# A change to a kernel

A Trainium2 kernel in Tile for eight cores. Each change is traced through the code before it is run; then its result is given, and at the end why.

## The inputs

From the reference program:

~~~python
kernel_name = 'mk_xattn_ffn_d1_seqx_r4_490dae'
~~~

The reference program's inputs, by name, type and shape, before any split over the cores:

~~~text
x: bfloat16 [2, 1024, 256]
ctx_1024: bfloat16 [2, 77, 256]
L0_xattn_W_attn: bfloat16 [256, 768]
L0_xattn_b_attn: bfloat16 [768]
L0_xattn_W_proj: bfloat16 [256, 256]
L0_xattn_b_proj: bfloat16 [256]
L0_ffn_W_fc: bfloat16 [1024, 256]
L0_ffn_ln_w: bfloat16 [1024]
L0_ffn_ln_b: bfloat16 [1024]
L0_ffn_W_proj: bfloat16 [256, 1024]
~~~

## The kernel

This version passes the check below. Parts that the changes do not touch are left out, as marked.

~~~python
from contextlib import ExitStack
from concourse import bass, mybir
BF = mybir.dt.bfloat16
F32 = mybir.dt.float32
I32 = mybir.dt.int32
AL = mybir.AluOpType
AF = mybir.ActivationFunctionType
AX = mybir.AxisListType
EXT = 80
NK = 9
NEG = -1e30
UNITS = [[[0, 1], [2, 3, 4]], [[0, 1], [2, 3], [4, 5], [6, 7, 8]]]
def input_shard_spec():
    return {"x": ("core_a", None, None), "ctx_1024": ("core_a", None, None)}
def kernel(tc, ins, outs):
    nc = tc.nc
    with ExitStack() as es:
        Kern(tc, nc, ins, outs[0], es).run()
class Kern:
    def __init__(self, tc, nc, ins, out, es):
        self.tc, self.nc, self.ins, self.out = tc, nc, ins, out
        self.cp = es.enter_context(tc.sbuf_pool(name="const", bufs=1))
        self.wk = es.enter_context(tc.sbuf_pool(name="work", bufs=3))
        self.pp = es.enter_context(tc.sbuf_pool(name="pt", bufs=4))
        self.ps_s = es.enter_context(tc.psum_pool(name="ps_s", bufs=3))
        self.ps_a = es.enter_context(tc.psum_pool(name="ps_a", bufs=1))
        self.ps_m = es.enter_context(tc.psum_pool(name="ps_m", bufs=1))
    def ct(self, shape, dt, name):
        return self.cp.tile(shape, dt, name=name)
    def pm(self):
        return self.ps_m.tile([128, 512], F32, name="pm")
    def loads(self):
        nc, ins, ct = self.nc, self.ins, self.ct
# ... lines 34 to 36 left out
        xv = x[0].rearrange("(t p) d -> p t d", p=128)
        def xl(eng, t2):
            eng.dma_start(out=self.xt[:, 2 * t2:2 * t2 + 2, :], in_=xv[:, 2 * t2:2 * t2 + 2, :])
        self.wa = ct([128, 2, 768], BF, "wa")
# ... lines 41 to 43 left out
        self.wTf = ct([128, 2, 1024], BF, "wTf")
        self.wTo = ct([128, 8, 256], BF, "wTo")
        self.wp = ct([128, 4, 256], BF, "wp")
        self.lnr = ct([16, 128], BF, "lnr")
        self.ones_f = ct([1, 2], F32, "ones_f")
        nc.vector.memset(self.ones_f[:], 0.0)
        dmy = ct([1, 2], F32, "dmy")
        nc.scalar.activation(out=dmy[:], in_=self.ones_f[:], func=AF.Exp)
        self.wrm = ct([128, 512], BF, "wrm")
        nc.vector.memset(self.wrm[:], 0.0)
        xl(nc.sync, 0)
        nc.scalar.dma_start(out=self.brow[:], in_=b_attn[0:512].rearrange("(t p) -> t p", p=128))
        xl(nc.sync, 1)
        nc.scalar.dma_start(out=self.ctxs[:], in_=ctx[0])
        nc.sync.dma_start(out=self.wa[:], in_=ins["L0_xattn_W_attn"].rearrange("(k p) c -> p k c", p=128))
        xl(nc.scalar, 2)
        nc.sync.dma_start(out=self.bvv[:], in_=b_attn[512:768].rearrange("(o q c) -> o q c", o=1, q=1).broadcast_to([128, 3, 256]))
        xl(nc.scalar, 3)
        nc.sync.dma_start_transpose(out=self.wTf[:], in_=ins["L0_ffn_W_fc"][:, :])
        nc.sync.dma_start_transpose(out=self.wTo[:], in_=ins["L0_ffn_W_proj"][:, :])
        nc.sync.dma_start(out=self.lnr[0:8, :], in_=ins["L0_ffn_ln_w"].rearrange("(t p) -> t p", p=128))
        nc.sync.dma_start(out=self.lnr[8:16, :], in_=ins["L0_ffn_ln_b"].rearrange("(t p) -> t p", p=128))
        nc.vector.memset(self.wp[:].rearrange("p a b -> p (a b)").bitcast(F32), 0.0)
        wpv = w_proj.rearrange("(g h r) d -> h r g d", g=4, h=4, r=16)
        for h in range(4):
            nc.sync.dma_start(out=self.wp[32 * h:32 * h + 16, :, :], in_=wpv[h])
        nc.sync.dma_start(out=self.wp[16:17, 0, :], in_=ins["L0_xattn_b_proj"].rearrange("(o c) -> o c", o=1))
    def consts(self):
        nc, ct = self.nc, self.ct
        IS = self.IS = ct([128, 160], BF, "IS")
        self.ident = IS[:, 0:128]
        V = self.V = ct([128, NK, 16, 32], BF, "V")
        self.Vi = V[:].rearrange("p k h c -> p (k h c)").bitcast(I32)
        pidx = ct([128, 1], I32, "pidx")
        nc.gpsimd.iota(pidx[:], pattern=[[0, 1]], base=0, channel_multiplier=1)
        nc.gpsimd.memset(IS[:, 0:128], 1.0)
        nc.gpsimd.affine_select(out=IS[:, 0:128], in_=IS[:, 0:128], pattern=[[1, 128]], compare_op=AL.is_equal, fill=0.0, base=0, channel_multiplier=-1)
        xi = ct([128, 212], F32, "xi")
        nc.gpsimd.iota(xi[:].rearrange("p (a b) -> p a b", b=4), pattern=[[1, 53], [0, 4]], base=-21, channel_multiplier=0, allow_small_or_imprecise_dtypes=True)
# ... lines 83 to 94 left out
        self.xnT = ct([128, 2, 1152], BF, "xnT")
        self.KT = ct([128, 2, 1152], BF, "KT")
# ... lines 97 to 102 left out
        self.onesf = ct([128, 1], F32, "onesf")
        nc.vector.memset(self.onesf[:], 1.0)
        self.ones = ct([128, 128], BF, "ones")
# ... lines 106 to 118 left out
    def consts_b(self):
        nc, ct = self.nc, self.ct
        cf, xi, ii = self.cc
        self.pmk = ct([128, 2, 128], BF, "pmk")
        nc.vector.tensor_copy(out=self.pmk[:], in_=cf[:, 2:4].unsqueeze(2).broadcast_to([128, 2, 128]))
        self.R = ct([128, 2, 32], BF, "R")
        nc.vector.tensor_scalar(out=self.R[:], in0=ii[:], scalar1=cf[:, 1:2], scalar2=NEG, op0=AL.is_le, op1=AL.mult)
    def consts2(self):
        nc, ct = self.nc, self.ct
        nc.gpsimd.memset(self.Vi[:, 0:512], 0x3F803F80)
        nc.gpsimd.tensor_copy(out=self.V[:, 0, :, 16:32], in_=self.onec0[:].unsqueeze(1).broadcast_to([128, 16, 16]))
        nc.gpsimd.memset(self.Vi[:, 512:1536], 0x3F803F80)
    def consts3(self):
        nc = self.nc
        nc.vector.tensor_scalar(out=self.bvv[:, 0, :], in0=self.bvv[:, 0, :], scalar1=self.rowm[:, 0:1], scalar2=None, op0=AL.mult)
    def ln_stats(self, tp):
        nc = self.nc
        st = self.wk.tile([128, 2, 6], F32, name="st")
        mv = self.wk.tile([128, 2, 2], F32, name="mv")
# ... lines 138 to 141 left out
        ve = self.wk.tile([128, 2], F32, name="ve")
        nc.vector.tensor_scalar_add(ve[:], mv[:, :, 1], 1e-5)
        rs = self.wk.tile([128, 2], F32, name="rs")
        nc.gpsimd.tensor_tensor(out=rs[:], in0=ve[:], in1=self.mhalf[:], op=AL.pow)
        self.lnd[tp] = (mv, rs)
    def slot(self):
        return self.ps_s.tile([128, 2, 512], F32, name="sps")
    def warm(self, n):
        t = self.pm()
        for _ in range(n):
            self.nc.tensor.matmul(t[:], lhsT=self.wrm[:, 0:128], rhs=self.wrm[:], start=True, stop=True)
    def T1(self, t, pt):
        nc = self.nc
        for hf in range(2):
            nc.tensor.matmul(pt[:, 160 * hf:160 * hf + 160], lhsT=self.xn[t // 2][t % 2][:, 128 * hf:128 * hf + 128], rhs=self.IS[:], start=True, stop=True, skip_group_check=True)
        ptv = pt[:, 0:320].rearrange("p (h c) -> p h c", h=2)
        nc.scalar.copy(out=self.xnT[:, :, EXT + 128 * t:EXT + 128 * t + 128], in_=ptv[:, :, 0:128])
        nc.scalar.copy(out=self.xqT[:, :, 32 * t:32 * t + 32], in_=ptv[:, :, 128:160])
    def ln_norm(self, tp, eng=None):
        mv, rs = self.lnd[tp]
        self.xn[tp] = []
        for q in range(2):
            xn = self.wk.tile([128, 256], BF, name="xn%d" % q)
            (eng or self.nc.vector).tensor_scalar(out=xn[:], in0=self.xt[:, 2 * tp + q, :], scalar1=mv[:, q, 0:1], scalar2=rs[:, q:q + 1], op0=AL.subtract, op1=AL.mult)
            self.xn[tp].append(xn)
    def ln_T(self, tp, split):
        nc = self.nc
        pt = self.slot()
# ... lines 170 to 173 left out
        c0 = EXT + 256 * tp
# ... lines 175 to 180 left out
        nc.scalar.copy(out=self.xqT[:, :, 64 * tp:64 * tp + 64].rearrange("p h (q c) -> p q h c", q=2), in_=ptv[:, :, :, 128:160])
    def k_proj(self, pk, n, hf, eng="act"):
        nc = self.nc
        for kd in range(2):
            nc.tensor.matmul(pk, lhsT=self.wa[:, kd, 256 + 128 * hf:384 + 128 * hf], rhs=self.xnT[:, kd, EXT + 512 * n:EXT + 512 * n + 512], start=(kd == 0), stop=(kd == 1))
        if eng:
            self.k_ev(pk, n, hf, eng)
    def k_ev(self, pk, n, hf, eng):
        nc = self.nc
        o = self.KT[:, hf, EXT + 512 * n:EXT + 512 * n + 512]
        if eng == "act":
            nc.scalar.activation(out=o, in_=pk, func=AF.Identity, bias=self.bcol[:, 2 + hf:3 + hf])
        else:
            nc.vector.tensor_scalar(out=o, in0=pk, scalar1=self.bcol[:, 2 + hf:3 + hf], scalar2=None, op0=AL.add)
    def q_mm(self, pq, n):
        nc = self.nc
        for hf in range(2):
            for kd in range(2):
                nc.tensor.matmul(pq[:, 128 * hf:128 * hf + 128], lhsT=self.wa[:, kd, 128 * hf:128 * hf + 128], rhs=self.xqT[:, kd, 128 * n:128 * n + 128], start=(kd == 0), stop=(kd == 1))
    def q_ev(self, pq, n, hf):
        self.nc.vector.scalar_tensor_tensor(out=self.QT[:, hf, :, 128 * n:128 * n + 128], in0=pq[:, 128 * hf:128 * hf + 128].unsqueeze(1).broadcast_to([128, 2, 128]),
                                            scalar=self.bcol[:, hf:hf + 1], in1=self.pmk[:], op0=AL.add, op1=AL.mult)
    def qk1(self):
        pq = self.pm()
        self.q_mm(pq, 1)
        self.q_ev(pq, 1, 0)
        self.q_ev(pq, 1, 1)
        sl = self.slot()
        self.k_proj(sl[:, 0, :], 1, 0, "dve")
    def k_m(self, n, hf, eng):
        self.k_proj(self.pm()[:], n, hf, eng)
    def v_mm(self, pv, ks):
        nc = self.nc
        for q, k in enumerate(ks):
            o = pv[:, 256 * q:256 * q + 256]
            for kd in range(2):
                nc.tensor.matmul(o, lhsT=self.xnT[:, kd, 128 * k:128 * k + 128], rhs=self.wa[:, kd, 512:768], start=(kd == 0), stop=(kd == 1 and k != 0), skip_group_check=True)
            if k == 0:
                nc.tensor.matmul(o, lhsT=self.IS[0:77, 0:128], rhs=self.ctxs[:], start=False, stop=True, skip_group_check=True)
    def v_ev(self, pv, ks, eng=None):
        n = len(ks)
        b0 = 0 if ks[0] == 0 else 1
        o = self.V[:, ks[0]:ks[0] + n, :, 0:16]
        i = pv[:, 0:256 * n].rearrange("p (t h c) -> p t h c", t=n, h=16)
        bb = self.bvv[:, b0:b0 + n, :].rearrange("p t (h c) -> p t h c", h=16)
        if eng is None:
            self.nc.vector.tensor_tensor(out=o, in0=i, in1=bb, op=AL.add)
        else:
            tmp = self.wk.tile([128, 2, 16, 16], F32, name="vtmp")
            self.nc.scalar.copy(out=tmp[:, 0:n], in_=i)
            self.nc.gpsimd.tensor_tensor(out=o, in0=tmp[:, 0:n], in1=bb, op=AL.add)
    def v_proj(self, ks):
        pv = self.pm()
        self.v_mm(pv, ks)
        self.v_ev(pv, ks)
    def kwin(self, s, k):
        lo, hi = 128 * s, 128 * s + 128
        i0 = 0 if k == 0 else 32 * k - 20
        return max(lo, i0), hi, i0
    def s_unit(self, s, g, ui):
        nc = self.nc
        u = UNITS[s][ui]
        hf = g // 2
        wins = [self.kwin(s, k) for k in u]
        offs, o = [], 0
        for a, b, _ in wins:
            offs.append(o)
            o += 2 * (b - a)
        sps = self.slot()
        for q, k in enumerate(u):
            a, b, i0 = wins[q]
            n = b - a
            ml, mh = max(a, i0), min(b, i0 + 32)
            for pi in range(2):
                r = (2 * g + pi) % 4
                rs_ = slice(32 * r, 32 * r + 32)
                ov = sps[:, pi, offs[q]:offs[q] + 2 * n].rearrange("p (h c) -> p h c", h=2)
                nc.tensor.matmul(ov, lhsT=self.KT[rs_, hf, 128 * k:128 * k + 128], rhs=self.QT[rs_, hf, :, a:b], start=(q == 0), stop=False, skip_group_check=True)
            if mh > ml:
                for pi in range(2):
                    r = (2 * g + pi) % 4
                    rs_ = slice(32 * r, 32 * r + 32)
                    ov = sps[:, pi, offs[q]:offs[q] + 2 * n].rearrange("p (h c) -> p h c", h=2)
                    LLs = self.LL[rs_, 0:128] if k == 0 else self.LL[rs_, 80:208]
                    nc.tensor.matmul(ov[:, :, ml - a:mh - a], lhsT=LLs, rhs=self.R[rs_, :, ml - i0:mh - i0], start=False, stop=False, skip_group_check=True)
        self.su[(s, g, ui)] = (sps, wins, offs, o)
    def exp_unit(self, s, g, ui):
        sps, wins, offs, o = self.su[(s, g, ui)]
        P = self.pp.tile([128, 2, 512], BF, name="P")
        self.nc.scalar.activation(out=P[:, :, 0:o], in_=sps[:, :, 0:o], func=AF.Exp, scale=0.25)
        self.pu[(s, g, ui)] = P
    def pv_unit(self, s, g, ui):
        nc = self.nc
        _, wins, offs, o = self.su[(s, g, ui)]
        P = self.pu[(s, g, ui)]
        u = UNITS[s][ui]
        kl = NK if s else 5
        if ui == 0:
            self.acc[(s, g)] = self.ps_a.tile([128, 512], F32, name="acc")
        acc = self.acc[(s, g)]
# ... lines 281 to 287 left out
    def norm(self, s, g):
        nc = self.nc
        acc = self.acc[(s, g)]
        yq = self.wk.tile([128, 4, 32], F32, name="yq")
        nc.vector.transpose(out=yq[:].rearrange("p b c -> p (b c)"), in_=acc[:, 0:128])
        rec = self.recs[:, s, g, :]
        nc.vector.reciprocal(out=rec, in_=yq[:, :, 16])
        yn = self.wk.tile([128, 4, 32], BF, name="yn")
        nc.vector.tensor_tensor(out=yn[:], in0=yq[:], in1=rec.unsqueeze(2).broadcast_to([128, 4, 32]), op=AL.mult)
        nc.vector.transpose(out=self.yT[:, s, g, :], in_=yn[:].rearrange("p b c -> p (b c)"))
    def wq_abs(self, w, wid):
        wf = w[:].rearrange("p a b -> p (a b)")
        ab = self.ct([128, 2048], BF, "wabs%d" % wid)
        self.nc.vector.tensor_single_scalar(ab[:].bitcast(I32), wf.bitcast(I32), 0x7FFF7FFF, op=AL.bitwise_and)
        return ab
    def wq_gamma(self, ab, wid):
        nc = self.nc
        pg = self.pm()
        for c in range(4):
            nc.tensor.matmul(pg[32 * c:32 * c + 32, :], lhsT=self.ones[:, 0:32], rhs=ab[:, 512 * c:512 * c + 512], start=True, stop=True, tile_position=(0, 32 * c))
        gs = self.ct([128, 1], F32, "gs%d" % wid)
        nc.vector.tensor_reduce(out=gs[:], in_=pg[:], axis=AX.X, op=AL.add)
        return gs
    def wq_thr(self, gs, wid):
        nc = self.nc
        p2 = self.pm()
        nc.tensor.matmul(p2[:, 0:1], lhsT=self.q32[:], rhs=gs[:], start=True, stop=True)
        th = self.ct([128, 2], F32, "th%d" % wid)
        nc.vector.tensor_scalar(out=th[:, 0:1], in0=p2[:, 0:1], scalar1=1.0 / (1024 * 256), scalar2=1e-6, op0=AL.mult, op1=AL.add)
        nc.vector.tensor_single_scalar(th[:, 1:2], th[:, 0:1], -0.5, op=AL.mult)
        nc.vector.tensor_single_scalar(th[:, 0:1], th[:, 0:1], 0.5, op=AL.mult)
        return th
    def wq_tern(self, w, th, wid, out):
        nc = self.nc
        wf = w[:].rearrange("p a b -> p (a b)")
        qa = self.ct([128, 2048], BF, "qa%d" % wid)
        qb = self.ct([128, 2048], BF, "qb%d" % wid)
        nc.vector.tensor_scalar(out=qa[:], in0=wf, scalar1=th[:, 0:1], scalar2=None, op0=AL.is_gt)
        nc.vector.tensor_scalar(out=qb[:], in0=wf, scalar1=th[:, 1:2], scalar2=None, op0=AL.is_lt)
        nc.gpsimd.tensor_tensor(out=out[:].rearrange("p a b -> p (a b)"), in0=qa[:], in1=qb[:], op=AL.subtract)
    def wconst(self):
        nc, ct = self.nc, self.ct
        self.q32 = ct([128, 128], F32, "q32")
        nc.gpsimd.memset(self.q32[:], 1.0 / 32.0)
    def lnw_cols(self):
        nc = self.nc
        pl = self.pm()
        nc.tensor.matmul(pl[:, 0:16], lhsT=self.lnr[:], rhs=self.IS[0:16, 0:16], start=True, stop=True)
        self.lwb = self.ct([128, 16], F32, "lwb")
        nc.vector.tensor_copy(out=self.lwb[:], in_=pl[:, 0:16])
        self.lbr = self.ct([128, 8, 128], BF, "lbr")
        nc.gpsimd.tensor_copy(out=self.lbr[:], in_=self.lwb[:, 8:16].unsqueeze(2).broadcast_to([128, 8, 128]))
    def wpr_scale(self):
        nc = self.nc
        for ht in range(8):
            nc.vector.tensor_scalar(out=self.wpr[:, ht, 0:256], in0=self.wqT[:, ht, :], scalar1=self.lwb[:, ht:ht + 1], scalar2=None, op0=AL.mult)
    def wcol(self, i):
        nc = self.nc
        p = self.pm()
        for ht in range(8):
            l, r = (self.ones[:], self.wpr[:, ht, 0:256]) if i == 0 else (self.lbr[:, ht, :], self.wqT[:, ht, :])
            nc.tensor.matmul(p[:, 0:256], lhsT=l, rhs=r, start=(ht == 0), stop=(ht == 7))
        if i == 0:
            self.cneg = self.ct([128, 256], F32, "cneg")
            nc.vector.tensor_scalar(out=self.cneg[:], in0=p[:, 0:256], scalar1=-1.0, scalar2=None, op0=AL.mult)
        else:
            self.bW = self.ct([128, 256], F32, "bW")
            nc.vector.tensor_copy(out=self.bW[:], in_=p[:, 0:256])
    def post_a(self, s):
        nc = self.nc
        px = self.pm()
        self.px = getattr(self, "px", {})
        self.px[s] = px
        nc.tensor.matmul(px[:, 0:256], lhsT=self.ident, rhs=self.xown[:, s, :], start=True, stop=False, skip_group_check=True)
        for g in range(3):
            nc.tensor.matmul(px[:, 0:256], lhsT=self.yT[:, s, g, :], rhs=self.wp[:, g, :], start=False, stop=False, skip_group_check=True)
    def post_a2(self, s):
        nc = self.nc
        px = self.px[s]
        nc.tensor.matmul(px[:, 0:256], lhsT=self.yT[:, s, 3, :], rhs=self.wp[:, 3, :], start=False, stop=True, skip_group_check=True)
        st = self.wk.tile([128, 6], F32, name="st1")
        nc.vector.bn_stats(out=st[:], in_=px[:, 0:256])
        mv = self.wk.tile([128, 2], F32, name="mv1")
        nc.vector.bn_aggr(out=mv[:], in_=st[:])
        ve = self.wk.tile([128, 1], F32, name="ve1")
        nc.vector.tensor_scalar_add(ve[:], mv[:, 1:2], 1e-5)
        rs = self.wk.tile([128, 1], F32, name="rs1")
        nc.gpsimd.tensor_tensor(out=rs[:], in0=ve[:], in1=self.mhalf[:, 0:1], op=AL.pow)
        self.pa[s] = (mv, rs)
    def post_b(self, s, act):
        nc = self.nc
        px = self.px[s]
        mv, rs = self.pa[s]
        xn = self.wk.tile([128, 256], BF, name="xn1")
        nc.vector.tensor_scalar(out=xn[:], in0=px[:, 0:256], scalar1=mv[:, 0:1], scalar2=rs[:], op0=AL.subtract, op1=AL.mult)
        pt = px
        for hf in range(2):
            nc.tensor.matmul(pt[:, 256 + 128 * hf:384 + 128 * hf], lhsT=xn[:, 128 * hf:128 * hf + 128], rhs=self.ident, start=True, stop=True, skip_group_check=True)
        x2T = self.x2T[s]
        (nc.scalar.copy if act else nc.vector.tensor_copy)(out=x2T[:], in_=pt[:, 256:512].rearrange("p (h c) -> p h c", h=2))
        xb = self.xb[s]
        nc.vector.tensor_tensor(out=xb[:], in0=px[:, 0:256], in1=self.bW[:], op=AL.add)
    def post_c(self, s):
        nc = self.nc
        x2T = self.x2T[s]
        sl = self.slot()
        ph = [sl[:, 0, :], sl[:, 1, :]]
        for hb in range(2):
            for q in range(4):
                ht = hb * 4 + q
                for kd in range(2):
                    nc.tensor.matmul(ph[hb][:, 128 * q:128 * q + 128], lhsT=self.wqf[:, kd, 128 * ht:128 * ht + 128], rhs=x2T[:, kd, :], start=(kd == 0), stop=(kd == 1))
        self.ph[s] = ph
    def post_d(self, s):
        nc = self.nc
        gT = self.gT[s]
        for hb in range(2):
            nc.scalar.activation(out=gT[:, 4 * hb:4 * hb + 4, :], in_=self.ph[s][hb].rearrange("p (a b) -> p a b", a=4), func=AF.Gelu)
    def post_e(self, s):
        nc = self.nc
        gT = self.gT[s]
        pp = self.slot()
        po, pg = pp[:, 0, :], pp[:, 1, :]
        for ht in range(8):
            nc.tensor.matmul(po[:, 0:257], lhsT=gT[:, ht, :], rhs=self.wpr[:, ht, 0:257], start=(ht == 0), stop=(ht == 7))
            nc.tensor.matmul(pg[:, 0:128], lhsT=gT[:, ht, :], rhs=gT[:, ht, :], start=(ht == 0), stop=(ht == 7))
        self.pe_[s] = (po, pg)
    def post_f(self, s, dst):
        nc = self.nc
        po, pg = self.pe_[s]
        xb = self.xb[s]
        mu = self.wk.tile([128, 4], F32, name="mu")
        junk = self.wk.tile([128, 128], F32, name="junk")
        nc.vector.tensor_scalar(out=mu[:, 0:1], in0=po[:, 256:257], scalar1=1.0 / 1024, scalar2=None, op0=AL.mult)
        nc.vector.tensor_tensor(out=mu[:, 2:3], in0=mu[:, 0:1], in1=mu[:, 0:1], op=AL.mult)
        nc.vector.scalar_tensor_tensor(out=junk[:], in0=pg[:, 0:128], scalar=1.0 / 1024, in1=self.ident, op0=AL.mult, op1=AL.mult, accum_out=mu[:, 1:2])
        nc.vector.tensor_scalar(out=mu[:, 3:4], in0=mu[:, 1:2], scalar1=mu[:, 2:3], scalar2=1e-5, op0=AL.subtract, op1=AL.add)
        rs2 = self.wk.tile([128, 1], F32, name="rs2")
        nc.gpsimd.tensor_tensor(out=rs2[:], in0=mu[:, 3:4], in1=self.mhalf[:, 0:1], op=AL.pow)
        t1 = self.wk.tile([128, 256], F32, name="t1")
        nc.vector.scalar_tensor_tensor(out=t1[:], in0=self.cneg[:], scalar=mu[:, 0:1], in1=po[:, 0:256], op0=AL.mult, op1=AL.add)
        nc.vector.scalar_tensor_tensor(out=dst, in0=t1[:], scalar=rs2[:], in1=xb[:], op0=AL.mult, op1=AL.add)
    def guard(self):
        nc = self.nc
        rv = self.recs[:].rearrange("p a b c -> p (a b c)")
        lo = self.wk.tile([128, 32], BF, name="glo")
        ok = self.wk.tile([128, 32], BF, name="gok")
        okc = self.wk.tile([128, 1], F32, name="gokc")
        nc.vector.tensor_scalar(out=lo[:], in0=rv, scalar1=2.0 ** -60, scalar2=None, op0=AL.is_ge)
        nc.vector.scalar_tensor_tensor(out=ok[:], in0=rv, scalar=2.0 ** 60, in1=lo[:], op0=AL.is_le, op1=AL.mult, accum_out=okc[:])
        self.okc = okc
    def guard2(self):
        nc = self.nc
        pg = self.ps_a.tile([128, 512], F32, name="acc")
        nc.tensor.matmul(pg[0:1, 0:1], lhsT=self.okc[:], rhs=self.onesf[:], start=True, stop=True)
        self.gpg = pg
    def guard3(self):
        nc = self.nc
        cnti = self.ct([1, 1], I32, "gcnti")
        nc.vector.tensor_copy(out=cnti[:], in_=self.gpg[0:1, 0:1])
        self.cnti = cnti
    def guard4(self):
        self.gv = self.nc.values_load(self.cnti[0:1, 0:1], min_val=0, max_val=4096)
    def slow(self, outt):
        nc, ct = self.nc, self.ct
        kq = ct([128, 4], F32, "s_kq")
        nc.gpsimd.iota(kq[:], pattern=[[1, 4]], base=80, channel_multiplier=4, allow_small_or_imprecise_dtypes=True)
        lim = ct([128, 2], F32, "s_lim")
        nc.gpsimd.tensor_copy(out=lim[:, 0:1], in_=kq[:, bass.ds(self.j, 1)])
        nc.gpsimd.tensor_single_scalar(lim[:, 1:2], lim[:, 0:1], 512.0, op=AL.add)
        kidx = ct([128, 1152], F32, "s_kidx")
        nc.gpsimd.iota(kidx[:], pattern=[[1, 1152]], base=0, channel_multiplier=0, allow_small_or_imprecise_dtypes=True)
        nc.gpsimd.memset(kidx[:, 77:80], 1e9)
        mask = ct([128, 2, 1152], BF, "s_mask")
        S = ct([128, 1152], F32, "s_S")
        P = ct([128, 1152], BF, "s_P")
        PT = ct([128, 9, 128], BF, "s_PT")
        PTf = PT[:].rearrange("p k q -> p (k q)")
        Y = ct([128, 32, 32], BF, "s_Y")
        sm = ct([128, 4], F32, "s_sm")
        QZ = ct([128, 2, 16, 128], BF, "s_QZ")
        nc.gpsimd.memset(QZ[:], 0.0)
        for i in range(8):
            r = slice(32 * (i % 4), 32 * (i % 4) + 32)
            for s in range(2):
                nc.gpsimd.tensor_copy(out=QZ[r, s, 2 * i:2 * i + 2, :], in_=self.QT[r, i // 4, :, 128 * s:128 * s + 128])
        for s in range(2):
            nc.vector.tensor_scalar(out=mask[:, s, :], in0=kidx[:], scalar1=lim[:, s:s + 1], scalar2=NEG, op0=AL.is_gt, op1=AL.mult)
        with self.tc.For_i(0, 32, 1) as e:
            self.slow_head(e, QZ[:].rearrange("p s e q -> p (s e) q"), mask, S, P, PT, PTf, Y, sm)
        for s in range(2):
            for g in range(4):
                ty = self.ps_a.tile([128, 512], F32, name="acc")
                nc.tensor.matmul(ty[:, 0:128], lhsT=Y[:, 16 * s + 4 * g:16 * s + 4 * g + 4, :].rearrange("p h c -> p (h c)"), rhs=self.ident, start=True, stop=True)
                nc.vector.tensor_copy(out=self.yT[:, s, g, :], in_=ty[:, 0:128])
            self.post_a(s)
            self.post_a2(s)
            self.post_b(s, False)
            self.post_c(s)
            self.post_d(s)
            if s == 0:
                self.post_e(0)
                self.post_f(0, outt)
    def slow_head(self, e, QZ, mask, S, P, PT, PTf, Y, sm):
        nc = self.nc
        sl, pm = self.slot(), self.pm()
        mk = mask[:, bass.ds(e // 16, 1), :].rearrange("p a b -> p (a b)")
        q = QZ[:, bass.ds(e, 1), :].rearrange("p a b -> p (a b)")
        for o, c0, n in ((sl[:, 0, :], 0, 512), (sl[:, 1, :], 512, 512), (pm[:, 0:128], 1024, 128)):
            nc.tensor.matmul(o, lhsT=q, rhs=self.KT[:, bass.ds((e // 8) % 2, 1), c0:c0 + n].rearrange("p a b -> p (a b)"), start=True, stop=True)
        nc.vector.tensor_tensor(out=S[:, 0:1024], in0=sl[:].rearrange("p a b -> p (a b)"), in1=mk[:, 0:1024], op=AL.add)
        nc.vector.tensor_tensor(out=S[:, 1024:1152], in0=pm[:, 0:128], in1=mk[:, 1024:1152], op=AL.add)
        nc.vector.tensor_reduce(out=sm[:, 0:1], in_=S[:], axis=AX.X, op=AL.max)
        nc.vector.tensor_single_scalar(sm[:, 1:2], sm[:, 0:1], -0.25, op=AL.mult)
        nc.scalar.activation(out=P[:], in_=S[:], func=AF.Exp, bias=sm[:, 1:2], scale=0.25)
        st, pt = self.slot(), self.pm()
        for k in range(NK):
            o = st[:, k // 4, 128 * (k % 4):128 * (k % 4) + 128] if k < 8 else pt[:, 0:128]
            nc.tensor.matmul(o, lhsT=P[:, 128 * k:128 * k + 128], rhs=self.ident, start=True, stop=True, skip_group_check=True)
        nc.vector.tensor_copy(out=PTf[:, 0:1024], in_=st[:].rearrange("p a b -> p (a b)"))
        nc.vector.tensor_copy(out=PTf[:, 1024:1152], in_=pt[:, 0:128])
        acc = self.ps_a.tile([128, 512], F32, name="acc")
        for k in range(NK):
            nc.tensor.matmul(acc[:, 0:32], lhsT=PT[:, k, :], rhs=self.V[:, k, bass.ds(e % 16, 1), :].rearrange("p a b -> p (a b)"), start=(k == 0), stop=(k == NK - 1))
        nc.vector.reciprocal(out=sm[:, 2:3], in_=acc[:, 16:17])
        nc.vector.tensor_scalar(out=Y[:, bass.ds(e, 1), :].rearrange("p a b -> p (a b)"), in0=acc[:, 0:32], scalar1=sm[:, 2:3], scalar2=None, op0=AL.mult)
    def run(self):
        tc, nc, ct = self.tc, self.nc, self.ct
        self.lnd, self.su, self.pu, self.xn = {}, {}, {}, {}
        self.pa, self.ph, self.pe_ = {}, {}, {}
        outt = [ct([128, 256], BF, "outt%d" % s) for s in range(2)]
        recv = [ct([128, 8, 256], BF, "recv%d" % s) for s in range(2)]
        self.recs = ct([128, 2, 4, 4], F32, "recs")
        self.x2T = [ct([128, 2, 128], BF, "x2T%d" % s) for s in range(2)]
        self.xb = [ct([128, 256], F32, "xb%d" % s) for s in range(2)]
        self.gT = [ct([128, 8, 128], BF, "gT%d" % s) for s in range(2)]
        self.yT = ct([128, 2, 4, 128], BF, "yT")
        self.xqT = ct([128, 2, 256], BF, "xqT")
        self.QT = ct([128, 2, 2, 256], BF, "QT")
        self.bcol = ct([128, 4], F32, "bcol")
        self.wqf = ct([128, 2, 1024], BF, "wqf")
        self.wqT = ct([128, 8, 256], BF, "wqT")
        self.wpr = ct([128, 8, 258], BF, "wpr")
        self.acc = {}
        self.xown = ct([128, 2, 256], BF, "xown")
        x = self.ins["x"]
        with tc.manual_schedule():
            self.loads()
            self.consts()
            self.warm(11)
            pb = self.ps_a.tile([128, 512], F32, name="acc")
            nc.tensor.matmul(pb[:, 0:4], lhsT=self.brow[:], rhs=self.IS[0:4, 0:4], start=True, stop=True, skip_group_check=True)
            for hf in range(2):
                nc.tensor.matmul(pb[:, 64 + 77 * hf:64 + 77 * hf + 77], lhsT=self.ctxs[:, 128 * hf:128 * hf + 128], rhs=self.IS[0:77, 0:77], start=True, stop=True, skip_group_check=True)
            nc.scalar.copy(out=self.bcol[:], in_=pb[:, 0:4])
            nc.scalar.copy(out=self.KT[:, :, 0:77], in_=pb[:, 64:218].rearrange("p (h c) -> p h c", h=2))
            self.ln_stats(0)
            self.ln_stats(1)
# ... lines 546 to 551 left out
            nc.gpsimd.memset(self.Vi[:, 1536:2304], 0x3F803F80)
            self.ln_T(0, True)
            self.ln_T(1, True)
            pq = self.pm()
            ksl = self.slot()
            self.q_mm(pq, 0)
            self.k_proj(ksl[:, 0, :], 0, 0)
            self.q_ev(pq, 0, 0)
            vsl = self.slot()
            self.v_mm(vsl[:, 0, :], [0, 1])
            self.s_unit(0, 0, 0)
            self.exp_unit(0, 0, 0)
            self.v_mm(vsl[:, 1, :], [2, 3])
            self.ln_norm(2)
            self.q_ev(pq, 0, 1)
            self.consts3()
            self.v_ev(vsl[:, 0, :], [0, 1])
            t4 = self.ps_a.tile([128, 512], F32, name="acc")
            self.T1(4, t4)
            t5 = self.pm()
            self.T1(5, t5)
            kh1 = self.ps_a.tile([128, 512], F32, name="acc")
            self.k_proj(kh1[:], 0, 1, None)
            self.s_unit(0, 0, 1)
            self.k_ev(kh1[:], 0, 1, "act")
            self.exp_unit(0, 0, 1)
            v45 = self.pm()
            self.v_mm(v45, [4, 5])
            self.v_ev(vsl[:, 1, :], [2, 3])
            self.ln_norm(3)
            self.v_ev(v45, [4, 5])
            batches = [[(0, g, 0), (0, g, 1)] for g in range(4)] + [[(1, g, 2 * e), (1, g, 2 * e + 1)] for g in range(4) for e in range(2)]
            fill = {}
            def at(i, f, *a):
                fill.setdefault(i, []).append((f, a))
            def k1():
                sl = self.slot()
                self.k_proj(sl[:, 0, :], 1, 0, None)
                self.k_proj(sl[:, 1, :], 1, 1, None)
                self.k_ev(sl[:, 0, :], 1, 0, "dve")
                self.k_ev(sl[:, 1, :], 1, 1, "act")
            def q1():
                pq = self.pm()
                self.q_mm(pq, 1)
                self.q_ev(pq, 1, 0)
                self.q_ev(pq, 1, 1)
            def v1():
                sl = self.slot()
                self.v_mm(sl[:, 0, :], [6, 7])
                self.v_mm(sl[:, 1, :], [8])
                self.v_ev(sl[:, 0, :], [6, 7])
                self.v_ev(sl[:, 1, :], [8])
            W = {0: self.wTo, 1: self.wTf}
            O = {0: self.wqT, 1: self.wqf}
            ab, gs, th = {}, {}, {}
            def absw(i):
                ab[i] = self.wq_abs(W[i], i)
            def gam(i):
                gs[i] = self.wq_gamma(ab[i], i)
            def thr(i):
                th[i] = self.wq_thr(gs[i], i)
                self.wq_tern(W[i], th[i], i, O[i])
            at(0, self.ln_T, 3, False)
            at(0, absw, 0)
            at(0, self.wconst)
            at(1, k1)
            at(1, gam, 0)
            at(1, absw, 1)
            at(2, q1)
            at(2, v1)
            at(3, thr, 0)
            at(4, gam, 1)
            at(5, thr, 1)
            at(5, lambda: nc.gpsimd.dma_start(out=self.xown[:], in_=x[0].rearrange("(s p u) d -> p s u d", s=2, u=4)[:, :, bass.ds(self.j, 1), :]))
            at(5, lambda: nc.gpsimd.memset(self.wpr[:, :, 256:258], 1.0))
            at(4, self.lnw_cols)
            at(6, self.wpr_scale)
            at(7, self.wcol, 0)
            at(8, self.wcol, 1)
            at(9, self.post_a, 0)
            at(9, self.post_a2, 0)
            at(10, self.post_b, 0, False)
            n = len(batches)
            for b in range(n):
                if b + 1 < n:
# ... lines 637 to 639 left out
                if b == n - 1:
                    self.post_a(1)
                for q in range(2):
                    self.pv_unit(*batches[b][q])
# ... lines 644 to 651 left out
            def store(s):
                for b in range(2):
                    eng = nc.sync if b == 0 else nc.scalar
                    eng.dma_start(out=outv[s, b], in_=recv[s][:, 4 * b:4 * b + 4, :])
            self.post_c(0)
            self.post_d(0)
            self.post_a2(1)
            self.guard()
            self.guard2()
            self.post_e(0)
            self.post_b(1, True)
            self.guard3()
            self.post_c(1)
            self.post_d(1)
            self.post_f(0, outt[0][:])
            self.guard4()
            with tc.If(self.gv < 4096, preferred_fallthrough_block=False):
                self.slow(outt[0][:])
            with tc.collective(replica_groups=[list(range(8))], shared_outs=[recv[0][:], recv[1][:]], sems=2) as cc:
                i0 = cc.remote_dma_broadcast_einops(recv[0][:], outt[0][:], remote_sem=cc.sems[0], repeat="R p f -> S p R f")
                self.post_e(1)
                self.post_f(1, outt[1][:])
                i1 = cc.remote_dma_broadcast_einops(recv[1][:], outt[1][:], remote_sem=cc.sems[1], repeat="R p f -> S p R f")
                cc.wait_inc(cc.sems[0], i0, acquire=[recv[0][:]])
                store(0)
# ... lines 677 to 679 left out
~~~

## The check

Each version is built for the chip and then run in the instruction-level simulator with its race detector on. The run must end, and the outputs must be finite and agree with the reference within bounds. A version can fail by a data race, a semaphore race, a deadlock, NaN or inf, wrong values, a read of memory that it has not written, or a refusal by the build. The simulator fills memory that was never written with NaN and refuses most reads of bytes that still belong to an earlier tile. Tile gives a tile its slot at its first write; tiles of one tag take their slots in the order in which the code first writes them, while other ready work may be reordered; a deadlock over slots is found when the kernel is built.

## Change 1, to the kernel above

~~~diff
--- before.py
+++ after.py
@@ -59,10 +59,10 @@
         xl(nc.scalar, 2)
         nc.sync.dma_start(out=self.bvv[:], in_=b_attn[512:768].rearrange("(o q c) -> o q c", o=1, q=1).broadcast_to([128, 3, 256]))
         xl(nc.scalar, 3)
-        nc.sync.dma_start_transpose(out=self.wTf[:], in_=ins["L0_ffn_W_fc"][:, :])
-        nc.sync.dma_start_transpose(out=self.wTo[:], in_=ins["L0_ffn_W_proj"][:, :])
         nc.sync.dma_start(out=self.lnr[0:8, :], in_=ins["L0_ffn_ln_w"].rearrange("(t p) -> t p", p=128))
         nc.sync.dma_start(out=self.lnr[8:16, :], in_=ins["L0_ffn_ln_b"].rearrange("(t p) -> t p", p=128))
+        nc.sync.dma_start_transpose(out=self.wTo[:], in_=ins["L0_ffn_W_proj"][:, :])
+        nc.sync.dma_start_transpose(out=self.wTf[:], in_=ins["L0_ffn_W_fc"][:, :])
         nc.vector.memset(self.wp[:].rearrange("p a b -> p (a b)").bitcast(F32), 0.0)
         wpv = w_proj.rearrange("(g h r) d -> h r g d", g=4, h=4, r=16)
         for h in range(4):
@@ -192,6 +192,13 @@
             nc.scalar.activation(out=o, in_=pk, func=AF.Identity, bias=self.bcol[:, 2 + hf:3 + hf])
         else:
             nc.vector.tensor_scalar(out=o, in0=pk, scalar1=self.bcol[:, 2 + hf:3 + hf], scalar2=None, op0=AL.add)
+    def k_part(self, pk, n, hf, q):
+        c0 = EXT + 512 * n + 256 * q
+        for kd in range(2):
+            self.nc.tensor.matmul(pk[:, 0:256], lhsT=self.wa[:, kd, 256 + 128 * hf:384 + 128 * hf], rhs=self.xnT[:, kd, c0:c0 + 256], start=(kd == 0), stop=(kd == 1))
+    def k_pev(self, pk, n, hf, q):
+        c0 = EXT + 512 * n + 256 * q
+        self.nc.scalar.activation(out=self.KT[:, hf, c0:c0 + 256], in_=pk[:, 0:256], func=AF.Identity, bias=self.bcol[:, 2 + hf:3 + hf])
     def q_mm(self, pq, n):
         nc = self.nc
         for hf in range(2):
@@ -304,46 +311,39 @@
         nc = self.nc
         pg = self.pm()
         for c in range(4):
-            nc.tensor.matmul(pg[32 * c:32 * c + 32, :], lhsT=self.ones[:, 0:32], rhs=ab[:, 512 * c:512 * c + 512], start=True, stop=True, tile_position=(0, 32 * c))
+            nc.tensor.matmul(pg[:], lhsT=self.ones[:], rhs=ab[:, 512 * c:512 * c + 512], start=(c == 0), stop=(c == 3))
+        return pg
+    def wq_red(self, pg, wid):
+        nc = self.nc
         gs = self.ct([128, 1], F32, "gs%d" % wid)
         nc.vector.tensor_reduce(out=gs[:], in_=pg[:], axis=AX.X, op=AL.add)
-        return gs
-    def wq_thr(self, gs, wid):
-        nc = self.nc
-        p2 = self.pm()
-        nc.tensor.matmul(p2[:, 0:1], lhsT=self.q32[:], rhs=gs[:], start=True, stop=True)
         th = self.ct([128, 2], F32, "th%d" % wid)
-        nc.vector.tensor_scalar(out=th[:, 0:1], in0=p2[:, 0:1], scalar1=1.0 / (1024 * 256), scalar2=1e-6, op0=AL.mult, op1=AL.add)
-        nc.vector.tensor_single_scalar(th[:, 1:2], th[:, 0:1], -0.5, op=AL.mult)
-        nc.vector.tensor_single_scalar(th[:, 0:1], th[:, 0:1], 0.5, op=AL.mult)
+        nc.vector.tensor_scalar(out=th[:, 0:1], in0=gs[:], scalar1=0.5 / (1024 * 256), scalar2=0.5e-6, op0=AL.mult, op1=AL.add)
+        nc.vector.tensor_scalar(out=th[:, 1:2], in0=gs[:], scalar1=-0.5 / (1024 * 256), scalar2=-0.5e-6, op0=AL.mult, op1=AL.add)
         return th
-    def wq_tern(self, w, th, wid, out):
+    def wq_cmp(self, w, th, wid):
         nc = self.nc
         wf = w[:].rearrange("p a b -> p (a b)")
         qa = self.ct([128, 2048], BF, "qa%d" % wid)
         qb = self.ct([128, 2048], BF, "qb%d" % wid)
         nc.vector.tensor_scalar(out=qa[:], in0=wf, scalar1=th[:, 0:1], scalar2=None, op0=AL.is_gt)
         nc.vector.tensor_scalar(out=qb[:], in0=wf, scalar1=th[:, 1:2], scalar2=None, op0=AL.is_lt)
-        nc.gpsimd.tensor_tensor(out=out[:].rearrange("p a b -> p (a b)"), in0=qa[:], in1=qb[:], op=AL.subtract)
-    def wconst(self):
-        nc, ct = self.nc, self.ct
-        self.q32 = ct([128, 128], F32, "q32")
-        nc.gpsimd.memset(self.q32[:], 1.0 / 32.0)
-    def lnw_cols(self):
-        nc = self.nc
-        pl = self.pm()
-        nc.tensor.matmul(pl[:, 0:16], lhsT=self.lnr[:], rhs=self.IS[0:16, 0:16], start=True, stop=True)
+        return qa, qb
+    def wq_sub(self, eng, q, out, lo, hi):
+        eng.tensor_tensor(out=out[:].rearrange("p a b -> p (a b)")[:, lo:hi], in0=q[0][:, lo:hi], in1=q[1][:, lo:hi], op=AL.subtract)
+    def lnw_cols(self, pl):
+        nc = self.nc
+        nc.tensor.matmul(pl, lhsT=self.lnr[:], rhs=self.IS[0:16, 0:16], start=True, stop=True, skip_group_check=True)
         self.lwb = self.ct([128, 16], F32, "lwb")
-        nc.vector.tensor_copy(out=self.lwb[:], in_=pl[:, 0:16])
+        nc.vector.tensor_copy(out=self.lwb[:], in_=pl)
         self.lbr = self.ct([128, 8, 128], BF, "lbr")
         nc.gpsimd.tensor_copy(out=self.lbr[:], in_=self.lwb[:, 8:16].unsqueeze(2).broadcast_to([128, 8, 128]))
-    def wpr_scale(self):
-        nc = self.nc
-        for ht in range(8):
-            nc.vector.tensor_scalar(out=self.wpr[:, ht, 0:256], in0=self.wqT[:, ht, :], scalar1=self.lwb[:, ht:ht + 1], scalar2=None, op0=AL.mult)
+    def wpr_scale(self, eng, hts):
+        for ht in hts:
+            eng.tensor_scalar(out=self.wpr[:, ht, 0:256], in0=self.wqT[:, ht, :], scalar1=self.lwb[:, ht:ht + 1], scalar2=None, op0=AL.mult)
     def wcol(self, i):
         nc = self.nc
-        p = self.pm()
+        p = self.pm() if i else self.slot()[:, 0, :]
         for ht in range(8):
             l, r = (self.ones[:], self.wpr[:, ht, 0:256]) if i == 0 else (self.lbr[:, ht, :], self.wqT[:, ht, :])
             nc.tensor.matmul(p[:, 0:256], lhsT=l, rhs=r, start=(ht == 0), stop=(ht == 7))
@@ -374,19 +374,29 @@
         rs = self.wk.tile([128, 1], F32, name="rs1")
         nc.gpsimd.tensor_tensor(out=rs[:], in0=ve[:], in1=self.mhalf[:, 0:1], op=AL.pow)
         self.pa[s] = (mv, rs)
-    def post_b(self, s, act):
+    def post_bx(self, s):
         nc = self.nc
         px = self.px[s]
         mv, rs = self.pa[s]
-        xn = self.wk.tile([128, 256], BF, name="xn1")
+        xn = self.xn1[s] = self.wk.tile([128, 256], BF, name="xn1")
         nc.vector.tensor_scalar(out=xn[:], in0=px[:, 0:256], scalar1=mv[:, 0:1], scalar2=rs[:], op0=AL.subtract, op1=AL.mult)
-        pt = px
+    def post_b(self, s, act):
+        nc = self.nc
+        pt = px = self.px[s]
+        xn = self.xn1[s]
         for hf in range(2):
             nc.tensor.matmul(pt[:, 256 + 128 * hf:384 + 128 * hf], lhsT=xn[:, 128 * hf:128 * hf + 128], rhs=self.ident, start=True, stop=True, skip_group_check=True)
         x2T = self.x2T[s]
         (nc.scalar.copy if act else nc.vector.tensor_copy)(out=x2T[:], in_=pt[:, 256:512].rearrange("p (h c) -> p h c", h=2))
-        xb = self.xb[s]
-        nc.vector.tensor_tensor(out=xb[:], in0=px[:, 0:256], in1=self.bW[:], op=AL.add)
+    def post_bb(self, s, add):
+        nc = self.nc
+        xb, px = self.xb[s], self.px[s]
+        if add:
+            nc.vector.tensor_tensor(out=xb[:], in0=px[:, 0:256], in1=self.bW[:], op=AL.add)
+        else:
+            nc.vector.tensor_copy(out=xb[:], in_=px[:, 0:256])
+    def post_bw(self, s):
+        self.nc.vector.tensor_tensor(out=self.xb[s][:], in0=self.xb[s][:], in1=self.bW[:], op=AL.add)
     def post_c(self, s):
         nc = self.nc
         x2T = self.x2T[s]
@@ -402,28 +412,34 @@
         nc = self.nc
         gT = self.gT[s]
         for hb in range(2):
-            nc.scalar.activation(out=gT[:, 4 * hb:4 * hb + 4, :], in_=self.ph[s][hb].rearrange("p (a b) -> p a b", a=4), func=AF.Gelu)
+            nc.scalar.activation(out=gT[:, 4 * hb:4 * hb + 4, 0:128], in_=self.ph[s][hb].rearrange("p (a b) -> p a b", a=4), func=AF.Gelu)
     def post_e(self, s):
         nc = self.nc
         gT = self.gT[s]
-        pp = self.slot()
-        po, pg = pp[:, 0, :], pp[:, 1, :]
-        for ht in range(8):
-            nc.tensor.matmul(po[:, 0:257], lhsT=gT[:, ht, :], rhs=self.wpr[:, ht, 0:257], start=(ht == 0), stop=(ht == 7))
-            nc.tensor.matmul(pg[:, 0:128], lhsT=gT[:, ht, :], rhs=gT[:, ht, :], start=(ht == 0), stop=(ht == 7))
+        pg = (self.ps_a.tile([128, 512], F32, name="acc"))[:]
+        po = self.slot()[:, 0, :]
+        if s == 0:
+            self.guard2(pg)
+        for hb in range(2):
+            for ht in range(4 * hb, 4 * hb + 4):
+                nc.tensor.matmul(pg[:, 0:129], lhsT=gT[:, ht, 0:128], rhs=gT[:, ht, 0:129], start=(ht == 0), stop=(ht == 7), skip_group_check=True)
+            for ht in range(4 * hb, 4 * hb + 4):
+                nc.tensor.matmul(po[:, 0:256], lhsT=gT[:, ht, 0:128], rhs=self.wpr[:, ht, 0:256], start=(ht == 0), stop=(ht == 7))
         self.pe_[s] = (po, pg)
-    def post_f(self, s, dst):
+    def post_f(self, s, dst, mid=None):
         nc = self.nc
         po, pg = self.pe_[s]
         xb = self.xb[s]
         mu = self.wk.tile([128, 4], F32, name="mu")
         junk = self.wk.tile([128, 128], F32, name="junk")
-        nc.vector.tensor_scalar(out=mu[:, 0:1], in0=po[:, 256:257], scalar1=1.0 / 1024, scalar2=None, op0=AL.mult)
+        nc.vector.tensor_scalar(out=mu[:, 0:1], in0=pg[:, 128:129], scalar1=1.0 / 1024, scalar2=None, op0=AL.mult)
         nc.vector.tensor_tensor(out=mu[:, 2:3], in0=mu[:, 0:1], in1=mu[:, 0:1], op=AL.mult)
         nc.vector.scalar_tensor_tensor(out=junk[:], in0=pg[:, 0:128], scalar=1.0 / 1024, in1=self.ident, op0=AL.mult, op1=AL.mult, accum_out=mu[:, 1:2])
         nc.vector.tensor_scalar(out=mu[:, 3:4], in0=mu[:, 1:2], scalar1=mu[:, 2:3], scalar2=1e-5, op0=AL.subtract, op1=AL.add)
         rs2 = self.wk.tile([128, 1], F32, name="rs2")
         nc.gpsimd.tensor_tensor(out=rs2[:], in0=mu[:, 3:4], in1=self.mhalf[:, 0:1], op=AL.pow)
+        if mid:
+            mid()
         t1 = self.wk.tile([128, 256], F32, name="t1")
         nc.vector.scalar_tensor_tensor(out=t1[:], in0=self.cneg[:], scalar=mu[:, 0:1], in1=po[:, 0:256], op0=AL.mult, op1=AL.add)
         nc.vector.scalar_tensor_tensor(out=dst, in0=t1[:], scalar=rs2[:], in1=xb[:], op0=AL.mult, op1=AL.add)
@@ -436,15 +452,13 @@
         nc.vector.tensor_scalar(out=lo[:], in0=rv, scalar1=2.0 ** -60, scalar2=None, op0=AL.is_ge)
         nc.vector.scalar_tensor_tensor(out=ok[:], in0=rv, scalar=2.0 ** 60, in1=lo[:], op0=AL.is_le, op1=AL.mult, accum_out=okc[:])
         self.okc = okc
-    def guard2(self):
-        nc = self.nc
-        pg = self.ps_a.tile([128, 512], F32, name="acc")
-        nc.tensor.matmul(pg[0:1, 0:1], lhsT=self.okc[:], rhs=self.onesf[:], start=True, stop=True)
+    def guard2(self, pg):
+        self.nc.tensor.matmul(pg[0:1, 200:201], lhsT=self.okc[:], rhs=self.onesf[:], start=True, stop=True, skip_group_check=True)
         self.gpg = pg
     def guard3(self):
         nc = self.nc
         cnti = self.ct([1, 1], I32, "gcnti")
-        nc.vector.tensor_copy(out=cnti[:], in_=self.gpg[0:1, 0:1])
+        nc.vector.tensor_copy(out=cnti[:], in_=self.gpg[0:1, 200:201])
         self.cnti = cnti
     def guard4(self):
         self.gv = self.nc.values_load(self.cnti[0:1, 0:1], min_val=0, max_val=4096)
@@ -482,7 +496,9 @@
                 nc.vector.tensor_copy(out=self.yT[:, s, g, :], in_=ty[:, 0:128])
             self.post_a(s)
             self.post_a2(s)
+            self.post_bx(s)
             self.post_b(s, False)
+            self.post_bb(s, True)
             self.post_c(s)
             self.post_d(s)
             if s == 0:
@@ -514,20 +530,20 @@
     def run(self):
         tc, nc, ct = self.tc, self.nc, self.ct
         self.lnd, self.su, self.pu, self.xn = {}, {}, {}, {}
-        self.pa, self.ph, self.pe_ = {}, {}, {}
+        self.pa, self.ph, self.pe_, self.xn1 = {}, {}, {}, {}
         outt = [ct([128, 256], BF, "outt%d" % s) for s in range(2)]
         recv = [ct([128, 8, 256], BF, "recv%d" % s) for s in range(2)]
         self.recs = ct([128, 2, 4, 4], F32, "recs")
         self.x2T = [ct([128, 2, 128], BF, "x2T%d" % s) for s in range(2)]
         self.xb = [ct([128, 256], F32, "xb%d" % s) for s in range(2)]
-        self.gT = [ct([128, 8, 128], BF, "gT%d" % s) for s in range(2)]
+        self.gT = [ct([128, 8, 130], BF, "gT%d" % s) for s in range(2)]
         self.yT = ct([128, 2, 4, 128], BF, "yT")
         self.xqT = ct([128, 2, 256], BF, "xqT")
         self.QT = ct([128, 2, 2, 256], BF, "QT")
         self.bcol = ct([128, 4], F32, "bcol")
         self.wqf = ct([128, 2, 1024], BF, "wqf")
         self.wqT = ct([128, 8, 256], BF, "wqT")
-        self.wpr = ct([128, 8, 258], BF, "wpr")
+        self.wpr = ct([128, 8, 256], BF, "wpr")
         self.acc = {}
         self.xown = ct([128, 2, 256], BF, "xown")
         x = self.ins["x"]
@@ -555,16 +571,20 @@
             pq = self.pm()
             ksl = self.slot()
             self.q_mm(pq, 0)
-            self.k_proj(ksl[:, 0, :], 0, 0)
+            self.k_part(ksl[:, 0, :], 0, 0, 0)
             self.q_ev(pq, 0, 0)
+            self.k_part(ksl[:, 1, :], 0, 0, 1)
+            self.k_pev(ksl[:, 0, :], 0, 0, 0)
             vsl = self.slot()
             self.v_mm(vsl[:, 0, :], [0, 1])
             self.s_unit(0, 0, 0)
+            self.k_pev(ksl[:, 1, :], 0, 0, 1)
             self.exp_unit(0, 0, 0)
             self.v_mm(vsl[:, 1, :], [2, 3])
             self.ln_norm(2)
             self.q_ev(pq, 0, 1)
             self.consts3()
+            self.lnw_cols(pb[:, 256:272])
             self.v_ev(vsl[:, 0, :], [0, 1])
             t4 = self.ps_a.tile([128, 512], F32, name="acc")
             self.T1(4, t4)
@@ -604,33 +624,50 @@
             W = {0: self.wTo, 1: self.wTf}
             O = {0: self.wqT, 1: self.wqf}
             ab, gs, th = {}, {}, {}
+            pgm, th, qq = {}, {}, {}
             def absw(i):
-                ab[i] = self.wq_abs(W[i], i)
+                pgm[i] = self.wq_abs(W[i], i)
             def gam(i):
-                gs[i] = self.wq_gamma(ab[i], i)
-            def thr(i):
-                th[i] = self.wq_thr(gs[i], i)
-                self.wq_tern(W[i], th[i], i, O[i])
+                pgm[i] = self.wq_gamma(pgm[i], i)
+            def red(i):
+                th[i] = self.wq_red(pgm[i], i)
+            def cmp(i):
+                qq[i] = self.wq_cmp(W[i], th[i], i)
+            def sub(i, eng, lo, hi):
+                self.wq_sub(eng, qq[i], O[i], lo, hi)
+            def k1e():
+                sl = self.slot()
+                self.k_proj(sl[:, 0, :], 1, 0, None)
+                self.k_proj(sl[:, 1, :], 1, 1, None)
+                self.k_ev(sl[:, 0, :], 1, 0, "dve")
+                self.k_ev(sl[:, 1, :], 1, 1, "dve")
+            def pre():
+                for s_ in range(2):
+                    nc.gpsimd.memset(self.gT[s_][:, :, 128:130], 1.0)
+                nc.gpsimd.dma_start(out=self.xown[:], in_=x[0].rearrange("(s p u) d -> p s u d", s=2, u=4)[:, :, bass.ds(self.j, 1), :])
             at(0, self.ln_T, 3, False)
             at(0, absw, 0)
-            at(0, self.wconst)
-            at(1, k1)
+            at(0, pre)
+            at(1, q1)
             at(1, gam, 0)
-            at(1, absw, 1)
-            at(2, q1)
-            at(2, v1)
-            at(3, thr, 0)
-            at(4, gam, 1)
-            at(5, thr, 1)
-            at(5, lambda: nc.gpsimd.dma_start(out=self.xown[:], in_=x[0].rearrange("(s p u) d -> p s u d", s=2, u=4)[:, :, bass.ds(self.j, 1), :]))
-            at(5, lambda: nc.gpsimd.memset(self.wpr[:, :, 256:258], 1.0))
-            at(4, self.lnw_cols)
-            at(6, self.wpr_scale)
-            at(7, self.wcol, 0)
-            at(8, self.wcol, 1)
-            at(9, self.post_a, 0)
-            at(9, self.post_a2, 0)
-            at(10, self.post_b, 0, False)
+            at(2, k1e)
+            at(2, red, 0)
+            at(3, cmp, 0)
+            at(3, sub, 0, nc.gpsimd, 0, 2048)
+            at(3, self.wpr_scale, nc.gpsimd, range(8))
+            at(4, v1)
+            at(4, absw, 1)
+            at(5, gam, 1)
+            at(5, self.post_a, 0)
+            at(6, red, 1)
+            at(6, self.post_a2, 0)
+            at(7, cmp, 1)
+            at(7, self.post_bx, 0)
+            at(8, self.post_b, 0, False)
+            at(8, self.post_bb, 0, False)
+            at(8, sub, 1, nc.vector, 0, 2048)
+            at(9, self.wcol, 1)
+            at(10, self.post_c, 0)
             n = len(batches)
             for b in range(n):
                 if b + 1 < n:
@@ -653,17 +690,18 @@
                 for b in range(2):
                     eng = nc.sync if b == 0 else nc.scalar
                     eng.dma_start(out=outv[s, b], in_=recv[s][:, 4 * b:4 * b + 4, :])
-            self.post_c(0)
             self.post_d(0)
+            self.wcol(0)
+            self.guard()
             self.post_a2(1)
-            self.guard()
-            self.guard2()
+            self.post_bx(1)
             self.post_e(0)
             self.post_b(1, True)
-            self.guard3()
+            self.post_bw(0)
             self.post_c(1)
             self.post_d(1)
-            self.post_f(0, outt[0][:])
+            self.post_f(0, outt[0][:], self.guard3)
+            self.post_bb(1, True)
             self.guard4()
             with tc.If(self.gv < 4096, preferred_fallthrough_block=False):
                 self.slow(outt[0][:])
~~~

### Trace

1. Hunks in the diff's order.
   - loads: the `lnr` DMAs move ahead of the two transposes, and `wTo` now precedes `wTf`; all are on `nc.sync`.
   - `k_part`, `k_pev`: half-width K projection, 256 columns each, into `ksl[:, 0]` and `ksl[:, 1]`.
   - `wq_*`: the gamma sum becomes one accumulated matmul and `q32` goes. The tile `pg` (tag `pm`, one slot) is now returned and read later by `wq_red`.
   - `lnw_cols` takes a PSUM slice; `wpr_scale` takes an engine; `wcol(0)` uses a slot of `ps_s`.
   - `post_b` is split into `post_bx`, `post_b`, `post_bb`, `post_bw`, with the new dict `xn1`.
   - `gT` widens to 130 columns and `wpr` narrows to 256. `post_e` puts `pg` in tag `acc` and `guard2` inside it at column 200. `post_f` gets `mid`.
   - `slow` and `run`: new calls, a new fill table and a new tail order.

2. Loads. All moved DMAs write distinct tiles. The Trainium skill warns against two transposing streams in flight on different queues; both transposes stay on `nc.sync`, so there is still one stream. Closed.

3. K halves. With EXT = 80, q=0 covers `KT` columns 80..335 and q=1 covers 336..591. `s_unit(0,0,0)` reads k = 0 and 1, columns 0..255, which `k_pev(..., 0)` has written. `s_unit(0,0,1)` comes after the second `k_pev` and reads 256..639. Columns 592..639 were read before `k1` in the old text too. Any initial fill of them would be in the part left out, and the diff does not alter that first read. The two halves sit in two 2 KiB banks of one slot, so neither start flag clears the other's bits. `k1e` moves to batch 2. The s=1 units first appear in batch 4, whose `s_unit` is written at trip b=3, so `KT` and `QT` (q1 in batch 1) come first. `v1` in fill 4 precedes `pv_unit` of batch 5, which contains unit 3 (k = 6, 7, 8). Closed.

4. `lnw_cols(pb[:, 256:272])`. `pb` has the single `acc` slot and now lives until `tensor_copy(out=self.lwb[:], in_=pl)`. The next printed `acc` tile is `t4`, first written after it. Lines 546 to 551 are left out; whether they take an `acc` tile cannot be seen. The start flag clears bank bits, not data, and the earlier `pb` groups are complete. `lnr` rows 0..15 come from two DMAs issued in `loads`. `lwb` exists before `wpr_scale` in batch 3. Closed on the printed lines.

5. Gamma arithmetic. Four matmuls with `ones[128,128]` accumulate into `pg[:]`, start at c=0 and stop at c=3, 512 columns, one bank. Each partition then holds all column sums, and the reduce over 512 gives the full sum S on every partition. Old: four blocks of 32 partitions, each repeated 32 times, with `q32` = 1/32, giving S, then 0.5·(S/262144 + 1e-6). New: S·0.5/262144 + 0.5e-6. Equal, and the negative threshold likewise. `pgm[i]` holds `ab`, then `pg`; `gam` reads it before overwriting. Closed.

6. `pm`, one slot. The sequence over batches is:
   - batch 1: `q1`, whose `q_ev` ends the tile, then `gam(0)`;
   - batch 2: `red(0)`, with no `pm` write between;
   - batch 5: `gam(1)`, then at once `post_a(0)`, which calls `self.pm()`;
   - batch 6: `red(1)`.

   Question: does `px`'s first write wait on a reader that waits on it? The first matmul of `post_a(0)` needs `pg` released, hence `tensor_reduce` in `red(1)`, which is later in the text.

7. Following that wait. `red(1)` runs on VectorE and needs only `gam(1)`, which is earlier on TensorE. A cycle would need some VectorE instruction before `red(1)` that depends on a TensorE instruction after `post_a(0)`. The candidate is `norm(1, 0)`, which needs `pv_unit` of batch 5. If the fill ran before `pv_unit`, TensorE would hold `pv_unit` behind `post_a(0)` and VectorE would hold `red(1)` behind `norm`, a deadlock for in-order queues.

8. The fill loop is in the left-out lines. The explicit `if b == n - 1: self.post_a(1)` before `pv_unit` suggests that fills run after it, since otherwise a table entry would do. In that order `pv_unit` of batch 5 is ahead of `post_a(0)`. Batch 6 holds (1,1,0) and (1,1,1), which finishes no group, and the first fill of batch 6 is `red(1)`. The later `s_unit` and `exp_unit` work that queues behind `post_a(0)` feeds no VectorE instruction ahead of `red(1)`. So the wait costs time but closes no cycle. A builder that demanded release in text order would refuse it; that remains the open risk.

9. Rest of `pm`. `px[0]` lives from batch 5 to `post_bb(0, False)` in batch 8. `wcol(1)` follows in batch 9 and `post_a(1)` in batch 11. `px[1]` ends at `post_bb(1, True)`, before the `If`, where `slow` takes `pm`; `wcol(0)` avoids `pm`. Closed.

10. `px` contents. `post_a` starts 0:256, `post_a2` adds later, and no other start touches that bank between. `post_b` starts 256:512, which clears bits but keeps data, so `post_bb` still reads the sum. `xb[0]` is a copy in batch 8 and `post_bw(0)` adds `bW` after `wcol(1)`, before `post_f(0)`. In `slow`, `post_bb(s, True)` rebuilds it and `post_bx` sets `xn1`. Closed.

11. Slots of `ps_s`, three. At b=10 two are taken for batch 11 and `post_c(0)` takes the third. `post_d(0)` frees it, `wcol(0)` takes and frees one, then `po` and `post_c(1)` take two. `wqf` (sub 1) and `x2T[0]` come in batch 8, before `post_c(0)`. Closed.

12. `post_e`. `pre` writes `gT[:, :, 128:130]` as 1.0 on GpSimd in batch 0, and Gelu writes only 0:128. Column 128 of `pg` is therefore the row sum that `wpr` column 256 gave. `guard2` puts its count at `pg[0:1, 200:201]`; the following start at 0:129 clears the bank's bits but not that value, as the Trainium skill says of data outside the written columns. `guard3` runs through `mid`, before any later `acc` tile. In `slow`, `post_e(0)` repeats `guard2` with `okc` already written; nothing later reads that result. `recs` is complete before `guard`. Closed.

13. GpSimd operands: `wpr_scale`, `sub(0)` and the memsets use SBUF only, which its lack of PSUM access permits. `wpr` is complete before `wcol(0)` and `post_e`. `pre` uses `self.j`, whose definition is not printed. The space change is small: `q32` leaves, `gT` gains 64 bytes in all per partition. Closed.

14. Weighing. No wrong value, unwritten read or illegal operand follows from the printed lines. The riskiest new access is the first write of `post_a(0)` into the single `pm` slot, freed by `nc.vector.tensor_reduce(out=gs[:], in_=pg[:], ...)` in `red(1)`, which depends on nothing behind it. Forecast: it passes, with a slot deadlock as the likeliest alternative.

Verdict before the run: it passes the check (chance of passing: 72 in 100).

### Result

The version passed the check.

## Why change 1 passed

A near version deadlocked:

~~~text
concourse.bass_interp.DeadlockException: Deadlock detected!
Tile acc_341 (needed by I-342, InstMatmult from kernel.py::156) is waiting for a slot of tag 'acc' (without tag= or offset=, a tile's tag is its name) of pool 'ps_a' (bufs=1); all of that tag's slots are held by acc_222.
If the tiles on a line above must be live at the same time, raise bufs= for their tag or give some of them another tag.
Core 0, ins I-343, InstMatmult from kernel.py::156 deadlocked waiting for instruction I-342, InstMatmult from kernel.py::156 to start in instruction I-343
[cut]
~~~

From that version to this one:

~~~diff
--- before.py
+++ after.py
@@ -344,5 +344,5 @@
     def wcol(self, i):
         nc = self.nc
-        p = self.pm()
+        p = self.pm() if i else self.slot()[:, 0, :]
         for ht in range(8):
             l, r = (self.ones[:], self.wpr[:, ht, 0:256]) if i == 0 else (self.lbr[:, ht, :], self.wqT[:, ht, :])
@@ -585,4 +585,5 @@
             self.q_ev(pq, 0, 1)
             self.consts3()
+            self.lnw_cols(pb[:, 256:272])
             self.v_ev(vsl[:, 0, :], [0, 1])
             t4 = self.ps_a.tile([128, 512], F32, name="acc")
@@ -595,5 +596,4 @@
             self.k_ev(kh1[:], 0, 1, "act")
             self.exp_unit(0, 0, 1)
-            self.lnw_cols(pb[:, 256:272])
             v45 = self.pm()
             self.v_mm(v45, [4, 5])
~~~

The place most easily broken is the single slot of tag `acc` in pool `ps_a` (`bufs=1`). The change adds a late user of `pb`: `lnw_cols` writes `pb[:, 256:272]` with a matmul and reads it back with `nc.vector.tensor_copy(out=self.lwb[:], in_=pl)`. Until that copy is done, `pb` keeps the slot.

In the passing version `self.lnw_cols(pb[:, 256:272])` stands before `t4 = self.ps_a.tile(...)` and `self.T1(4, t4)`. So `pb`'s last matmul and its copy precede the first write of the next printed `acc` tile, and the slot comes free.

In the near version the call stood after `self.exp_unit(0, 0, 1)`, behind the `acc` tiles `t4` and `kh1`. The message says `acc_341`, needed by matmul I-342, waits while `acc_222` holds the slot. Line 156 is the matmul of `T1`, whose only printed call on an `acc` tile is `self.T1(4, t4)`, so `acc_341` is `t4`; the holder is `pb`, the earlier `acc` tile whose `lnw_cols` use is still to come. `t4`'s matmul then waits for a release that needs the `lnw_cols` matmul, placed later in TensorE's stream; the message shows I-343 waiting behind I-342. The rule, from the message and the code, is that a tile's last use must not have to wait behind the first write of the next tile in its only slot, as a later matmul on the same in-order engine does.

The other differing line, `p = self.pm() if i else self.slot()[:, 0, :]`, concerns `pm` and `ps_s`, not the tag named.

On a chip. No chip run of this version is shown, and a pass in the simulator leaves that open.

The trace in hindsight. The forecast was right. Step 4 decided it: it names the single `acc` slot, `pb`'s longer life and `t4`'s later first write. Step 14 puts the riskiest access elsewhere: "the first write of `post_a(0)` into the single `pm` slot". The run near this one broke at `acc` instead, in lines of step 4.

Step 2 is false in "All moved DMAs write distinct tiles": the two `lnr` DMAs write different rows of one tile, which is harmless. Step 3 is false where it says that `k_pev(..., 0)` has written columns 0..255: it writes 80..335, and columns 0..76 come from the copy out of `pb`. In step 12, "`recs` is complete before `guard`" and "nothing later reads that result" rest partly on left-out lines; no printed line contradicts either.

Step 13's "`gT` gains 64 bytes in all per partition" recounts correctly: two tiles gain 8 × 2 bf16 each, 32 bytes apiece.

Steps 3, 4, 7 and 8 rested partly on left-out lines; step 8 guessed the fill order. The pass settles that no slot cycle arises at `pm` or `acc`.

To carry over. When a change under `tc.manual_schedule()` adds a late matmul and read to an old PSUM tile in a `bufs=1` tag, check that the matmul stands before the first write of the next tile of that tag, where that write is also on TensorE, and that the read waits for nothing behind that write.
